# A change to a kernel

A Trainium2 kernel in raw Bass. Each change is traced through the code before it is run; then its result is given, and at the end why.

## The inputs

From the reference program:

~~~python
kernel_name = 'mk_vit_tower_cls_d2_tok_img768_r4_a4e19a'
~~~

The reference program's inputs, by name, type and shape:

~~~text
x: float32 [16, 3, 128, 128]
cls_tok: float32 [1, 1, 192]
L0_tok_ln1_g: float32 [768]
L0_tok_ln1_b: float32 [768]
L0_tok_W: float32 [768, 192]
L0_tok_b: float32 [192]
L0_tok_ln2_g: float32 [192]
L0_tok_ln2_b: float32 [192]
L0_attn_Wq: float32 [192, 192]
L0_attn_Wk: float32 [192, 192]
L0_attn_Wv: float32 [192, 192]
L0_attn_Wo: float32 [192, 192]
L0_ffn_attn_q: float32 [4, 192, 768]
L0_ffn_attn_k: float32 [4, 192, 768]
L0_ffn_attn_v: float32 [4, 192, 768]
L0_ffn_attn_o: float32 [4, 768, 192]
L0_ffn_ffn_wi: float32 [4, 192, 768]
L0_ffn_ffn_wo: float32 [4, 768, 192]
L0_ffn_ln1: float32 [4, 192]
L0_ffn_ln2: float32 [4, 192]
L0_ffn_ln_f: float32 [192]
L0_ffn_rel_emb: float32 [32, 12]
L0_ffn_gate_w: float32 [2, 192, 8]
L0_ffn_moe_w1: float32 [2, 8, 192, 768]
L0_ffn_moe_w2: float32 [2, 8, 768, 192]
L1_attn_sc_token: float32 [1, 196, 192]
L1_attn_W_qkv: float32 [192, 576]
L1_attn_W_proj: float32 [192, 192]
L1_attn_b_proj: float32 [192]
L1_ffn_w_fc_sh: float32 [192, 192]
L1_ffn_w_proj_sh: float32 [192, 192]
L1_ffn_w1: float32 [8, 192, 192]
L1_ffn_w2: float32 [8, 192, 192]
L1_ffn_router_w: float32 [8, 192]
L1_ffn_balance_bias: float32 [8]
~~~

## The kernel

This version passes the check below. Parts that the changes do not touch are left out, as marked.

~~~python
import numpy as np
import concourse.bass as bass
from concourse import mybir
from contextlib import ExitStack
F32 = mybir.dt.float32
U32 = mybir.dt.uint32
ALU = mybir.AluOpType
ACT = mybir.ActivationFunctionType
AX = mybir.AxisListType
ds = bass.ds
IMAGES, SIDE, PATCH, COLORS = 16, 8, 16, 3
D, DP = 192, 96
N = SIDE * SIDE + 1
GI = 4
G = IMAGES // GI
T = GI * N
HEADS, DH, DK = 12, 16, 64
F = 768
FC = F // 128
E = 8
SC = 196
SCH = SC // 2
HB = 6
NBUCKETS, MAX_DISTANCE = 32, 128
def bucket_one_hot():
    rel = np.arange(N - 1, -N, -1)
    nb, exact = NBUCKETS // 2, NBUCKETS // 4
    n = np.abs(rel)
    scale = np.float32(np.log(MAX_DISTANCE / exact))
    large = exact + (np.log(np.maximum(n, 1).astype(np.float32) / np.float32(exact)) / scale
                     * np.float32(nb - exact)).astype(np.int32)
    bucket = (rel > 0) * nb + np.where(n < exact, n, np.minimum(large, nb - 1))
    return (np.arange(NBUCKETS)[:, None] == bucket[None, :]).astype(np.float32)
class Count:
    LEAD = 4
    def __init__(self, sem, per):
        self.sem, self.per = sem, per
    def at(self, step, n):
        return (step + self.LEAD) * self.per + n
def vit_tower(nc, a, out):
    ctx = ExitStack()
    with ctx:
        def sb(name, shape, dt=F32):
            return ctx.enter_context(nc.sbuf_tensor(name, shape, dt))
        def ps(name, shape):
            return ctx.enter_context(nc.psum_tensor(name, shape, F32))
        counts = {}
        def count(name, engine, per=1):
            c = Count(ctx.enter_context(nc.semaphore(name)), per)
            counts.setdefault(engine, []).append(c)
            return c
        def sem(name):
            return ctx.enter_context(nc.semaphore(name))
# ... lines 54 to 70 left out
        kT = sb("kT", [128, FC, T])
        ctxT = qT
        v = sb("v", [N, GI, F])
        P = sb("P", [N, GI, HEADS * N])
        PT = sb("PT", [N, 2, HEADS * N])
        hid = sb("hid", [128, 2, FC, T])
# ... lines 77 to 79 left out
        biasq = sb("biasq", [N, HEADS * N])
        ident = sb("ident", [128, 128])
        ones = sb("ones", [DP, DP])
        eps5 = sb("eps5", [128, 1])
        eps6 = sb("eps6", [128, 1])
        onec = sb("onec", [128, 1])
        sel = sb("sel", [E, E, 128])
        cwT = sb("cwT", [E, T])
        mx = sb("mx", [N, GI, HEADS])
        sm = sb("sm", [N, GI, HEADS])
        lg = sb("lg", [N, GI, E])
        top = sb("top", [N, GI, E])
        idx = sb("idx", [N, GI, E], U32)
# ... lines 93 to 100 left out
        def part(p, *shape):
            n = int(np.prod(shape))
            x = moe[0:p, at[0]:at[0] + n]
            at[0] += n
            assert at[0] <= E * (2 * F + FC * D)
            names = "abcd"[:len(shape)]
            return x.rearrange(f"p ({' '.join(names)}) -> p {' '.join(names)}",
                               **dict(zip(names, shape))) if len(shape) > 1 else x
        X = part(128, COLORS * PATCH, SIDE * PATCH)
# ... lines 110 to 131 left out
        at[0] = 0
        lq = part(DP, 2, 3 * 128)
        lk = part(DP, 2, 3 * 128)
        lv = part(DP, 2, D)
        lp = part(DP, 2, D)
        scT = part(DP, 2, SC)
        ksc = part(128, 3, SC)
        vsc = part(SCH, 2, D)
        bpr = part(DP, 2)
        PL = part(N, 2, HEADS, N + SC)
        PTo = part(N, HEADS, N)
        PTs = part(SCH, HEADS, 2, N)
        m_up = wq, wk, wv, wi
        fup = part(DP, E + 1, 2, D)
        fdn = part(DP, E + 1, 2, D)
        rtr = part(DP, 2, E)
        q3 = qT[:, 0:3, :]
        k3 = kT[:, 0:3, :]
        va = v[:, :, 0:HEADS * (DH + 1)].rearrange("p i (h d) -> p i h d", h=HEADS)
        yc = kT[0:N, 3:5, 0:D]
        cT = xn2
        xg = xn1
        pq = ps("pq", [128, 4, 512])
        pa = [pq[:, 0, :], pq[:, 1, :]]
        pb = [pq[:, 2, :], pq[:, 3, :]]
        py = ps("py", [128, 2, 512])
        pn = ps("pn", [128, 512])
        pc = ps("pc", [128, 512])
        JOBS = [("q", j) for j in range(FC)] + [("k", j) for j in range(FC)]
        JOBS += [("v", i, s) for i in range(GI) for s in range(2)]
        JOBS += [("s", i, s) for i in range(GI) for s in range(2)]
        for i in range(GI):
            JOBS += [("pt", i, 0), ("pt", i, 1)]
            if i:
                JOBS += [("pv", i - 1)]
        JOBS += [("pv", GI - 1), ("o", 0), ("o", 1)]
        def place(h, starts):
            return h % starts * (HEADS // starts) + h // starts
        def by_dve(job):
            return job[0] in "so" or (job[0] == "pt" and job[2] == 1)
        NJ = len(JOBS)
        NJD = sum(by_dve(j) for j in JOBS)
        job_at = {j: k for k, j in enumerate(JOBS)}
        s_const = sem("s_const")
# ... lines 176 to 207 left out
        a_qkv = count("a_qkv", "scalar", 6 + GI)
# ... lines 209 to 213 left out
        a_ri = count("a_ri", "vector", GI)
        a_yn = count("a_yn", "vector", GI)
# ... lines 216 to 256 left out
        b_scv = sem("b_scv")
# ... lines 258 to 260 left out
        b_qkv = count("b_qkv", "scalar", 6 + GI)
# ... lines 262 to 268 left out
        b_yn = count("b_yn", "vector", GI)
        b_yt = count("b_yt", "tensor", GI)
        b_ct = count("b_ct", "scalar", GI)
# ... lines 272 to 287 left out
        def credits(eng, name):
            for c in counts.get(name, []):
                eng.sem_inc(c.sem, c.LEAD * c.per)
        def wait(eng, c, step, n):
            eng.wait_ge(c.sem, c.at(step, n))
        def grp(x, g):
            return x[:, :, ds(g * T, T)]
        def over(x, n):
            return x.unsqueeze(1).broadcast_to([x.shape[0], n, x.shape[1]])
        def norms_before1(t):
            return n_ms.at(0, 0) + (t * 2 - 1 if not (isinstance(t, int) and t == 0) else 0)
        def norms_before2(t):
            return n_ms.at(0, 0) + t * 2 + 2
# ... lines 301 to 344 left out
            def row(name, i):
                return a[name][ds(i, 1), :, :].rearrange("l (c p) n -> p (l c) n", c=2)
            def row128(name, i):
                return a[name][ds(i, 1), :, :].rearrange("l (j p) n -> p (l j) n", p=128)
# ... lines 349 to 383 left out
            for g in range(G):
                wait(sp, r_res, g, 1)
                for c in range(2):
                    sp.dma_start(out[c * DP:(c + 1) * DP, g * T:(g + 1) * T], hT[:, c, g * T:(g + 1) * T]).then_inc(s_out, 16)
            sp.wait_ge(s_out, 16 * 2 * G)
        TW = 16 * 14
        LW = 16 * (4 + 4 + 2 + 2 * E + 1)
        @block.gpsimd
        def _(pool):
            credits(pool, "gpsimd")
            for w in (tq, tk):
                pool.memset(w, 0.0).then_inc(s_const, 1)
            pool.memset(onec[:, :], 1.0).then_inc(s_const, 1)
            pool.memset(ones[:, :], 1.0 / D).then_inc(s_const, 1)
            pool.memset(eps5[:, :], 1e-5).then_inc(s_const, 1)
            pool.memset(eps6[:, :], 1e-6).then_inc(s_const, 1)
            pool.memset(ident[:, :], 0.0).then_inc(s_const, 1)
            pool.memset(sel[:, :, :], 0.0).then_inc(s_const, 1)
            pool.memset(tmask, 0.5).then_inc(s_const, 1)
            pool.memset(v[:, :, :], 1.0).then_inc(s_const, 1)
            pool.iota(iot[:, :, :], [[0, GI], [1, E]], base=0, channel_multiplier=0,
                      allow_small_or_imprecise_dtypes=True).then_inc(s_const, 1)
            pool.wait_ge(s_const, 11)
            pool.affine_select(out=ident[:, :], in_=ident[:, :], compare_op=ALU.not_equal, fill=1.0,
                               base=0, pattern=[[-1, 128]], channel_multiplier=1).then_inc(s_const, 1)
            pool.affine_select(out=sel[:, :, :], in_=sel[:, :, :], compare_op=ALU.not_equal, fill=1.0,
                               base=0, pattern=[[-1, E], [0, 128]], channel_multiplier=1).then_inc(s_const, 1)
            pool.affine_select(out=tmask, in_=tmask, compare_op=ALU.is_gt, fill=1.0,
                               base=0, pattern=[[-1, N]], channel_multiplier=1).then_inc(s_const, 1)
            def ln_block(k):
                with pool.Fori(0, G) as g:
                    wait(pool, l_xc, k * G + g, 1)
                    pool.tensor_tensor(sqg[:, :, :], xg[:, :, :], xg[:, :, :], ALU.mult).then_inc(l_sq.sem, 1)
            ln_block(0)
            ln_block(1)
            def n1(t):
                wait(pool, y_used, t - G, 1)
                pool.wait_ge(n_ms.sem, norms_before1(t))
                u = grp(uT, t % G)
                pool.tensor_tensor(sq1[:, :, :], u, u, ALU.mult).then_inc(n_sq.sem, 1)
            def a2(t, g):
                pass
            def a1n2(layer, t, tb, gb, kind):
                if tb is not None:
                    wait(pool, j_dve, tb, NJD)
                    pool.wait_ge(n_ms.sem, norms_before2(tb))
                    pool.tensor_tensor(sqg[:, :, :], grp(uT, gb), grp(uT, gb), ALU.mult).then_inc(n_sq.sem, 1)
                if t is not None and tb is not None:
                    n1(t + 1)
                if t is not None:
                    def norm(i):
                        wait(pool, p_inv, t, i + 1)
                        pi = P[:, i, :].rearrange("p (h k) -> p h k", h=HEADS)
                        pool.tensor_tensor(pi, pi, sm[:, i, :].unsqueeze(2).broadcast_to([N, HEADS, N]),
                                           ALU.mult).then_inc(p_nrm.sem, 1)
                    for i in range(GI):
                        wait(pool, p_max, t, i + 1)
# ... lines 441 to 446 left out
            def b(kind, pair, layer, t, m, g, ta):
                pass
            wait(pool, l_done, 2 * G - 1, 1)
            t5_layers(pool, n1, a2, a1n2, b)
            with pool.Fori(0, G) as g:
                wait(pool, y_used, 4 * G - 1, 1)
                wait(pool, f_ms, g - 1, 1)
                pool.tensor_tensor(sqg[:, :, :], grp(uT, g), grp(uT, g), ALU.mult).then_inc(f_sq.sem, 1)
            wait(pool, y_done, 4 * G - 1, 1)
            for w in (lq, lk):
# ... lines 457 to 459 left out
            with pool.Fori(0, G) as g:
                for e in range(E + 1):
                    hb = hid[0:DP, e % 2, 0:2, :]
                    h2 = hid[0:DP, e % 2, 2:4, :]
                    if e == 0:
                        wait(pool, r_act, g, 2)
                        wait(pool, r_dn, g - 1, E + 1)
                        pool.tensor_tensor(h2, hb, hb, ALU.mult).then_inc(r_sqr.sem, 1)
                    else:
                        wait(pool, r_mul, g, e)
                        pool.tensor_tensor(h2, hb, h2, ALU.mult).then_inc(r_sqr.sem, 1)
        @block.scalar
        def _(act):
            credits(act, "scalar")
            act.wait_ge(s_const, 14)
            act.wait_ge(t_st, SIDE)
            act.activation(rs1, mv1[:, :, 1], ACT.Sqrt, bias=eps5[:, :]).then_inc(t_sd, 1)
            act.wait_ge(s_tw, TW)
            with act.Fori(0, SIDE // 2) as it:
                for par in range(2):
                    w = it * 2 + par
# ... lines 481 to 488 left out
                    wait(act, t_ych, w, 3)
                    act.activation(rs2[:, par:par + 1], mv2[:, par, 1:2], ACT.Sqrt, bias=eps5[:, :]).then_inc(t_ysd.sem, 1)
            def ln_block(k):
                with act.Fori(0, G) as g:
                    wait(act, l_var, k * G + g, 1)
                    act.activation(rn[:, :], pn[0:DP, 0:T], ACT.Sqrt, bias=eps5[0:DP, :]).then_inc(l_sd.sem, 1)
            ln_block(0)
            with act.Fori(0, G) as g:
                for j in range(6):
                    wait(act, a_qk, g, j + 1)
                    if j == 0:
                        wait(act, a_s, g - 1, GI)
                    act.activation((q3 if j < 3 else k3)[:, j % 3, :], pa[j % 2][:, 0:T], ACT.Copy).then_inc(a_qkv.sem, 1)
                for i in range(GI):
                    wait(act, a_v, g, i + 1)
                    act.activation(va[:, i, :, 0:DH], pb[i % 2][0:N, 0:D].rearrange("p (h d) -> p h d", h=HEADS),
                                   ACT.Copy).then_inc(a_qkv.sem, 1)
                for i in range(GI):
                    wait(act, a_s, g, i + 1)
                    act.activation(P[:, i, :].rearrange("p (b x) -> p b x", b=4), pq[0:N, :, 0:3 * N], ACT.Square,
                                   scale=0.25, bias=onec[0:N, :]).then_inc(a_sqr.sem, 1)
                for i in range(GI):
                    wait(act, a_yt, g, i + 1)
                    act.activation(cT[:, :, i * N:(i + 1) * N], pc[0:DP, 0:2 * N].rearrange("p (c n) -> p c n", c=2),
                                   ACT.Copy).then_inc(a_ct.sem, 1)
            ln_block(1)
            def n1(t):
                act.wait_ge(n_ms.sem, norms_before1(t) + 1)
                act.activation(rn[:, :], pn[0:DP, 0:T], ACT.Sqrt, bias=eps6[0:DP, :]).then_inc(n_sd.sem, 1)
            def empty(t, job, dst, src, **kw):
                wait(act, j_full, t, job_at[job] + 1)
                act.activation(dst, src, ACT.Copy).then_inc(j_act.sem, 1)
            def a2(t, g):
                for k in range(job_at[("pt", 0, 0)], NJ):
                    job = JOBS[k]
                    if by_dve(job):
                        continue
                    i = job[1]
                    if job[0] == "pt":
                        empty(t, job, PT[:, i % 2, 0:HB * N], pa[k % 2][0:N, 0:HB * N])
                    else:
                        empty(t, job, ctxT[:, :, i * N:(i + 1) * N],
                              pa[k % 2][:, 0:HB * N].rearrange("p (j n) -> p j n", j=FC))
            def relus(t, ks, kind, m):
                for k in ks:
                    if k == 0:
                        wait(act, y_done, t - 1, 1)
                    wait(act, u_full[kind], m, k + 1)
                    act.activation(hid[:, 0, k, :], pb[k % 2][:, 0:T], ACT.Relu).then_inc(h_act[kind].sem, 1)
            def a1n2(layer, t, tb, gb, kind):
                if t is not None:
# ... lines 540 to 542 left out
                if tb is not None:
                    act.wait_ge(n_ms.sem, norms_before2(tb) + 1)
                    act.activation(rn[:, :], pn[0:DP, 0:T], ACT.Sqrt, bias=eps6[0:DP, :]).then_inc(n_sd.sem, 1)
                if t is not None:
                    for i in range(GI):
# ... lines 548 to 550 left out
            def b(kind, pair, layer, t, m, g, ta):
# ... lines 552 to 558 left out
                if kind == 1:
                    wait(act, g_ch, m, 7)
                    act.activation(gw[:, :, 1:2], gw[:, :, 0:1], ACT.Exp).then_inc(g_exp.sem, 1)
                    for e in range(1, E + 1):
                        if e >= 2:
                            wait(act, d_done, m, e - 1)
                        for k in range(FC):
                            wait(act, u_full[1], m, e * FC + k + 1)
                            act.activation(hid[:, e % 2, k, :], pb[k % 2][:, 0:T], ACT.Gelu).then_inc(h_act[1].sem, 1)
            def exp(t, i):
                wait(act, p_sub, t, i + 1)
                act.activation(P[:, i, :], P[:, i, :], ACT.Exp).then_inc(p_exp.sem, 1)
            def a1n2_first(layer, t, tb, gb, kind):
                a1n2(layer, t, tb, gb, kind)
                if tb is None:
                    for i in range(GI):
                        exp(t, i)
            t5_layers(act, n1, a2, a1n2_first, b)
            with act.Fori(0, G) as g:
                wait(act, f_ms, g, 1)
                wait(act, f_res, g - 1, 1)
                act.activation(rn[:, :], pn[0:DP, 0:T], ACT.Sqrt, bias=eps6[0:DP, :]).then_inc(f_sd.sem, 1)
            ln_block(2)
            for j in range(3):
                act.wait_ge(b_sc, j + 1)
                act.activation(ksc[:, j, :], pa[j % 2][:, 0:SC], ACT.Copy).then_inc(b_scv, 1)
            for j in range(2):
                act.wait_ge(b_sc, 4 + j)
                act.activation(vsc[:, j, :], pb[j % 2][0:SCH, 0:D], ACT.Copy).then_inc(b_scv, 1)
            with act.Fori(0, G) as g:
                for j in range(6):
                    wait(act, b_qk, g, j + 1)
                    act.activation((q3 if j < 3 else k3)[:, j % 3, :], pa[j % 2][:, 0:T], ACT.Copy,
                                   scale=DH ** -0.5 if j < 3 else 1.0).then_inc(b_qkv.sem, 1)
                for i in range(GI):
                    wait(act, b_v, g, i + 1)
                    act.activation(v[:, i, 0:D], pb[i % 2][0:N, 0:D], ACT.Copy).then_inc(b_qkv.sem, 1)
                def exps(i, s):
                    wait(act, b_mx, g, HB * i + s + 1)
                    if s == 0:
                        wait(act, b_pt, g, HB * max(0, i - 1))
                    for h in (2 * s, 2 * s + 1):
                        last = act.activation(PL[:, i % 2, h, :], pq[0:N, h % 4, 0:N + SC], ACT.Exp, bias=mx[:, i, h:h + 1],
                                              accum_out=sm[:, i, h:h + 1])
                    last.then_inc(b_ex.sem, 1)
                def empty_ct(i):
                    wait(act, b_yt, g, i + 1)
                    act.activation(cT[:, :, i * N:(i + 1) * N], pc[0:DP, 0:2 * N].rearrange("p (c n) -> p c n", c=2),
                                   ACT.Copy).then_inc(b_ct.sem, 1)
                for s in range(HB):
                    exps(0, s)
                for i in range(GI):
                    for s in range(HB):
                        if i + 1 < GI:
# ... lines 613 to 617 left out
            with act.Fori(0, G) as g:
                wait(act, r_log, g, 1)
                act.activation(lg[:, :, :].rearrange("p i e -> p (i e)"), pn[0:N, 0:GI * E], ACT.Sigmoid).then_inc(r_sig.sem, 1)
                for e in range(E + 1):
                    wait(act, r_sqr, g, e - 1) if e >= 2 else wait(act, r_sqr, g - 1, E + 1)
                    for k in range(2):
                        wait(act, r_up, g, 2 * e + k + 1)
                        act.activation(hid[0:DP, e % 2, k, :], pb[k][0:DP, 0:T], ACT.Relu).then_inc(r_act.sem, 1)
        @block.vector
        def _(dve):
            credits(dve, "vector")
            nlink = [0]
            def link(ins, c, step, fixed=False):
                nlink[0] += 1
                ins.then_inc(c.sem, 1)
                wait(dve, c, step, nlink[0])
                if fixed:
                    dve.sem_inc(s_held, 1)
# ... lines 636 to 643 left out
            dve.wait_ge(t_sd, 1)
            dve.reciprocal(rs1, rs1).then_inc(t_rs, 1)
            dve.wait_ge(t_rs, 1)
            dve.wait_ge(s_tw, TW)
            with dve.Fori(0, SIDE // 2) as it:
                for par in range(2):
                    w = it * 2 + par
                    wait(dve, t_tr, w - 2, 2)
                    dve.tensor_scalar(xnt[:, par, :].rearrange("p (r q) -> p r q", q=PATCH),
                                      X[:, :, ds(w * PATCH, PATCH)],
                                      mv1[:, ds(w, 1), 0:1].rearrange("p a b -> p (a b)"), rs1[:, ds(w, 1)],
                                      ALU.subtract, ALU.mult).then_inc(t_xn.sem, 1)
                    nlink[0] = 0
                    wait(dve, t_y, w, 1)
# ... lines 658 to 662 left out
                    dve.tensor_scalar(ynt[:, par, :], ytk[:, par, :], mv2[:, par, 0:1], rs2[:, par:par + 1],
                                      ALU.subtract, ALU.mult).then_inc(t_yn.sem, 1)
                    wait(dve, t_yt, w, 1)
                    for c in range(2):
# ... lines 667 to 683 left out
            def ln_block(k):
                with dve.Fori(0, G) as g:
                    s = k * G + g
                    wait(dve, l_mean, s, 1)
                    wait(dve, l_done, s - 1, 1)
                    dve.tensor_tensor(xg[:, :, :], grp(hT, g), over(pn[0:DP, 0:T], 2), ALU.subtract).then_inc(l_xc.sem, 1)
                    wait(dve, l_sd, s, 1)
                    dve.reciprocal(rn[:, :], rn[:, :]).then_inc(l_inv.sem, 1)
                    wait(dve, l_inv, s, 1)
                    dve.tensor_tensor(grp(uT, g), xg[:, :, :], over(rn[:, :], 2), ALU.mult).then_inc(l_done.sem, 1)
            dve.wait_ge(t_cls, 1)
            ln_block(0)
            dve.wait_ge(s_const, 14)
            with dve.Fori(0, G) as g:
                wait(dve, a_v, g - 1, GI)
                wait(dve, l_done, G - 1, 1)
                dve.tensor_copy(xg[:, :, :], grp(uT, g)).then_inc(a_xg.sem, 1)
                for i in range(GI):
                    wait(dve, a_sqr, g, i + 1)
                    p = P[:, i, :].rearrange("p (h n) -> p h n", h=HEADS)
                    dve.scalar_tensor_tensor(p, p, 1.0, over(tmask, HEADS), ALU.add, ALU.mult).then_inc(a_a.sem, 1)
                for i in range(GI):
                    wait(dve, a_y, g, i + 1)
                    y = pb[i % 2][0:N, 0:HEADS * (DH + 1)].rearrange("p (h d) -> p h d", h=HEADS)
                    r = sm[:, i, :]
                    dve.reciprocal(r.unsqueeze(2), y[:, :, DH:DH + 1]).then_inc(a_ri.sem, 1)
                    wait(dve, a_ri, g, i + 1)
                    if i >= 2:
                        wait(dve, a_yt, g, i - 1)
                    dve.tensor_tensor(yc[:, i % 2, :].rearrange("p (h d) -> p h d", h=HEADS), y[:, :, 0:DH],
                                      r.unsqueeze(2).broadcast_to([N, HEADS, DH]), ALU.mult).then_inc(a_yn.sem, 1)
                wait(dve, a_o, g, 1)
                dve.tensor_tensor(grp(hT, g), grp(hT, g), py[0:DP, :, 0:T], ALU.add).then_inc(a_res.sem, 1)
            wait(dve, a_res, G - 1, 1)
            ln_block(1)
            def norm(dst, which, g, layer, nth, signal):
                dve.wait_ge(n_sd.sem, nth)
                dve.reciprocal(rn[:, :], rn[:, :]).then_inc(n_inv.sem, 1)
                dve.wait_ge(n_inv.sem, nth)
                for c in range(2):
                    last = dve.scalar_tensor_tensor(dst[:, c, :], uT[:, c, ds(g * T, T)],
                                                    lnw[:, ds(layer, 1), which, c],
                                                    rn[:, :], ALU.mult, ALU.mult)
                last.then_inc(signal.sem, 1)
            def n1(t):
                wait(dve, j_full, t - 1, job_at[("v", GI - 1, 1)] + 1)
                norm(xn1, 0, t % G, t // G, norms_before1(t) + 1, n_x1)
            def a2(t, g):
                for i in range(GI):
                    k = job_at[("pt", i, 1)]
                    wait(dve, j_full, t, k + 1)
                    dve.tensor_copy(PT[:, i % 2, HB * N:], pa[k % 2][0:N, 0:HB * N]).then_inc(j_dve.sem, 1)
                for c in range(2):
                    k = job_at[("o", c)]
                    wait(dve, j_full, t, k + 1)
                    u = uT[:, c, ds(g * T, T)]
                    dve.tensor_tensor(u, u, pa[k % 2][0:DP, 0:T], ALU.add).then_inc(j_dve.sem, 1)
            def a1n2(layer, t, tb, gb, kind):
                if tb is not None:
# ... lines 743 to 745 left out
                if t is not None:
                    def total(i):
                        wait(dve, p_exp, t, i + 1)
                        dve.reduce_sum(sm[:, i, :], P[:, i, :].rearrange("p (h k) -> p h k", h=HEADS), AX.X).then_inc(p_sum.sem, 1)
                        wait(dve, p_sum, t, i + 1)
                        dve.reciprocal(sm[:, i, :], sm[:, i, :]).then_inc(p_inv.sem, 1)
                    wait(dve, j_full, t - 1, NJ)
                    for i in range(GI):
# ... lines 754 to 790 left out
            def top2(link, src):
                for i in range(GI):
                    last = dve.max(top[:, i, :], src[:, i, :])
                link(last, fixed=True)
                for i in range(GI):
                    last = dve.max_index(idx[:, i, :], top[:, i, :], src[:, i, :])
                link(last)
                link(dve.tensor_copy(idf[:, :, :], idx[:, :, :]))
                link(dve.tensor_tensor(m1[:, :, :], iot[:, :, :], idf[:, :, 0:1].broadcast_to([N, GI, E]), ALU.is_equal))
                link(dve.tensor_tensor(m2[:, :, :], iot[:, :, :], idf[:, :, 1:2].broadcast_to([N, GI, E]), ALU.is_equal))
# ... lines 801 to 815 left out
            with dve.Fori(0, G) as g:
# ... lines 817 to 819 left out
                def maxima(i, s):
                    wait(dve, b_s, g, HB * i + s + 1)
                    b = 2 * (s % 2)
                    dve.tensor_reduce(mx[:, i, 2 * s:2 * s + 2], pq[0:N, b:b + 2, 0:N + SC], AX.X, ALU.max,
                                      negate=True).then_inc(b_mx.sem, 1)
                for s in range(HB):
                    maxima(0, s)
                for i in range(GI):
                    wait(dve, b_y, g, i)
                    for s in range(HB):
# ... lines 830 to 835 left out
                        else:
                            src, dst = py[0:N, s % 2, 0:HB * N], PTo[:, HB * (s - 4):HB * (s - 3), :]
                            dst = dst.rearrange("p h n -> p (h n)")
                        dve.tensor_copy(dst, src).then_inc(b_pe.sem, 1)
                    wait(dve, b_ex, g, HB * (i + 1))
                    dve.reciprocal(sm[:, i, :], sm[:, i, :]).then_inc(b_ri.sem, 1)
                    wait(dve, b_ri, g, i + 1)
                    wait(dve, b_y, g, i + 1)
                    wait(dve, b_yt, g, max(0, i - 1))
                    dve.tensor_tensor(yc[:, i % 2, :].rearrange("p (h d) -> p h d", h=HEADS),
                                      pn[0:N, 0:D].rearrange("p (h d) -> p h d", h=HEADS),
                                      sm[:, i, :].unsqueeze(2).broadcast_to([N, HEADS, DH]), ALU.mult).then_inc(b_yn.sem, 1)
                wait(dve, b_o, g, 1)
                for c in range(2):
                    h = hT[:, c, ds(g * T, T)]
                    dve.scalar_tensor_tensor(h, py[0:DP, c, 0:T], bpr[:, c:c + 1], h, ALU.add, ALU.add).then_inc(b_res.sem, 1)
            wait(dve, b_res, G - 1, 2)
            ln_block(3)
            with dve.Fori(0, G) as g:
# ... lines 855 to 867 left out
                assert nlink[0] == r_ch.per, nlink
                dve.tensor_tensor(cw[:, :, :], m1[:, :, :], gw[:, :, 1:2].broadcast_to([N, GI, E]), ALU.mult).then_inc(r_cw.sem, 1)
                wait(dve, r_cwt, g, 1)
                dve.tensor_copy(cwT[:, :], pn[0:E, 0:T]).then_inc(r_cws.sem, 1)
                for e in range(1, E + 1):
                    hb = hid[0:DP, e % 2, 0:2, :]
# ... lines 874 to 876 left out
                    if e >= 2:
                        wait(dve, r_dn, g, e - 1)
                    dve.tensor_tensor(h2, hb, over(pc[0:DP, 0:T], 2), ALU.mult).then_inc(r_mul.sem, 1)
                wait(dve, r_dn, g, E + 1)
                dve.tensor_tensor(grp(hT, g), grp(hT, g), py[0:DP, :, 0:T], ALU.add).then_inc(r_res.sem, 1)
        @block.tensor
        def _(pe):
            credits(pe, "tensor")
            def mm2(dst, lhs, rhs):
                for c in range(2):
                    last = pe.matmul(dst, lhs(c), rhs(c), start=c == 0, stop=c == 1)
                return last
            pe.wait_ge(s_const, 14)
            pe.wait_ge(s_tw, TW)
            with pe.Fori(0, SIDE // 2) as it:
                for par in range(2):
                    w = it * 2 + par
                    wait(pe, t_xn, w, 1)
                    for half in range(2):
# ... lines 896 to 917 left out
            def ln_block(k):
                with pe.Fori(0, G) as g:
                    s = k * G + g
                    wait(pe, l_sd, s - 1, 1)
                    mm2(pn[0:DP, 0:T], lambda c: ones[:, :], lambda c: hT[:, c, ds(g * T, T)]).then_inc(l_mean.sem, 1)
                    wait(pe, l_sq, s, 1)
                    mm2(pn[0:DP, 0:T], lambda c: ones[:, :], lambda c: sqg[:, c, :]).then_inc(l_var.sem, 1)
            pe.wait_ge(t_cls, 1)
            ln_block(0)
            pe.wait_ge(s_aw, 16 * 6)
            pe.wait_ge(t_bev, 4)
            with pe.Fori(0, G) as g:
                wait(pe, a_xg, g, 1)
                for j in range(6):
                    if j < 2:
                        wait(pe, a_sqr, g - 1, GI)
                    else:
                        wait(pe, a_qkv, g, j - 1)
                    w = tq if j < 3 else tk
                    mm2(pa[j % 2][:, 0:T], lambda c: w[:, c, (j % 3) * 128:(j % 3 + 1) * 128],
                        lambda c: xg[:, c, :]).then_inc(a_qk.sem, 1)
                for i in range(GI):
                    if i < 2:
                        wait(pe, a_yn, g - 1, GI)
                    else:
                        wait(pe, a_qkv, g, 6 + i - 1)
                    mm2(pb[i % 2][0:N, 0:D], lambda c: xg[:, c, i * N:(i + 1) * N], lambda c: tv[:, c, :]).then_inc(a_v.sem, 1)
                wait(pe, a_qkv, g, 6 + GI)
                for i in range(GI):
                    wait(pe, a_sqr, g, i)
                    for h in range(HEADS):
                        r = 32 * (h % 4)
                        last = pe.matmul(pq[0:N, h % 4, h // 4 * N:(h // 4 + 1) * N],
                                         k3[r:r + DH, h // 4, i * N:(i + 1) * N],
                                         q3[r:r + DH, h // 4, i * N:(i + 1) * N], start=True, stop=True)
                    last.then_inc(a_s.sem, 1)
                wait(pe, a_sqr, g, GI)
                for i in range(GI):
                    wait(pe, a_a, g, i + 1)
                    if i >= 2:
                        wait(pe, a_yn, g, i - 1)
                    for h in range(HEADS):
                        last = pe.matmul(pb[i % 2][0:N, h * (DH + 1):(h + 1) * (DH + 1)], P[:, i, place(h, 4) * N:(place(h, 4) + 1) * N],
                                         va[:, i, h, :], start=True, stop=True)
                    last.then_inc(a_y.sem, 1)
                for i in range(GI):
                    wait(pe, a_yn, g, i + 1)
                    wait(pe, a_ct, g, i)
                    for c in range(2):
                        last = pe.transpose(pc[0:DP, c * N:(c + 1) * N], yc[:, i % 2, c * DP:(c + 1) * DP], ident[0:N, 0:N])
# ... lines 968 to 975 left out
            def n1(t):
                pe.wait_ge(n_sq.sem, norms_before1(t) + 1)
                pe.wait_ge(n_sd.sem, norms_before1(t))
                mm2(pn[0:DP, 0:T], lambda c: ones[:, :], lambda c: sq1[:, c, :]).then_inc(n_ms.sem, 1)
            def bank_free(t, k):
                step, kk = (t, k - 2) if k >= 2 else (t - 1, NJ + k - 2)
                mine = by_dve(JOBS[kk])
                n = sum(by_dve(j) == mine for j in JOBS[:kk + 1])
                wait(pe, j_dve if mine else j_act, step, n)
            def a2(t, g):
                for k in range(job_at[("pt", 0, 0)], NJ):
# ... lines 987 to 1031 left out
            def scores(t, i):
                wait(pe, j_act, t, 2 * FC)
                for s in range(2):
                    k = job_at[("s", i, s)]
                    bank_free(t, k)
                    for hh in range(HB):
                        h = 2 * hh + s
                        r = DK * s
                        last = pe.matmul(pa[k % 2][0:N, hh * N:(hh + 1) * N],
                                         qT[r:r + DK, h // 2, i * N:(i + 1) * N],
                                         kT[r:r + DK, h // 2, i * N:(i + 1) * N], start=True, stop=True)
                    last.then_inc(j_full.sem, 1)
            def b(kind, pair, layer, t, m, g, ta):
# ... lines 1045 to 1058 left out
                def down(e, experts):
                    w = wf[:, :, :] if e == 0 else w2[:, e - 1]
                    for o in range(2):
                        for k in range(FC):
                            last = pe.matmul(py[0:DP, o, 0:T], w[:, k, o * DP:(o + 1) * DP], hid[:, e % 2, k, :],
                                             start=e == 0 and k == 0, stop=e == experts and k == FC - 1)
                    return last
# ... lines 1066 to 1088 left out
                for e in range(1, E + 1):
                    pe.matmul(pc[:, 0:T], sel[:, e - 1, :], cwT[:, :], start=True, stop=True).then_inc(c_full.sem, 1)
                    if e < E:
                        up(e + 1)
                    wait(pe, h_mul, m, 2 * e)
                    last = down(e, E)
                    last.then_inc((d_done if e < E else y_done).sem, 1)
            wait(pe, l_sd, 2 * G - 1, 1)
            t5_layers(pe, n1, a2, a1n2, b)
            with pe.Fori(0, G) as g:
                wait(pe, f_sq, g, 1)
                wait(pe, f_sd, g - 1, 1)
                mm2(pn[0:DP, 0:T], lambda c: ones[:, :], lambda c: sqg[:, c, :]).then_inc(f_ms.sem, 1)
            wait(pe, f_res, G - 1, 1)
            wait(pe, f_sd, G - 1, 1)
            ln_block(2)
            pe.wait_ge(s_lw, LW)
            for j in range(3):
                if j == 2:
                    pe.wait_ge(b_scv, 1)
                mm2(pa[j % 2][:, 0:SC], lambda c: lk[:, c, j * 128:(j + 1) * 128], lambda c: scT[:, c, :]).then_inc(b_sc, 1)
            for j in range(2):
                mm2(pb[j][0:SCH, 0:D], lambda c: scT[:, c, j * SCH:(j + 1) * SCH], lambda c: lv[:, c, :]).then_inc(b_sc, 1)
            pe.wait_ge(b_scv, 5)
            with pe.Fori(0, G) as g:
                wait(pe, b_xg, g, 1)
                for j in range(6):
                    if j < 2:
                        wait(pe, b_ex, g - 1, HB * GI)
                    else:
                        wait(pe, b_qkv, g, j - 1)
                    w = lq if j < 3 else lk
                    mm2(pa[j % 2][:, 0:T], lambda c: w[:, c, (j % 3) * 128:(j % 3 + 1) * 128],
                        lambda c: xg[:, c, :]).then_inc(b_qk.sem, 1)
                for i in range(GI):
                    if i >= 2:
                        wait(pe, b_qkv, g, 6 + i - 1)
                    mm2(pb[i % 2][0:N, 0:D], lambda c: xg[:, c, i * N:(i + 1) * N], lambda c: lv[:, c, :]).then_inc(b_v.sem, 1)
                wait(pe, b_qkv, g, 6 + GI)
                def two_scores(i, s):
                    if HB * i + s >= 2:
                        wait(pe, b_ex, g, HB * i + s - 1)
                    for h in (2 * s, 2 * s + 1):
                        r = 32 * (h % 4)
                        q = q3[r:r + DH, h // 4, i * N:(i + 1) * N]
                        pe.matmul(pq[0:N, h % 4, 0:N], q, k3[r:r + DH, h // 4, i * N:(i + 1) * N], start=True, stop=True)
                        last = pe.matmul(pq[0:N, h % 4, N:N + SC], q, ksc[r:r + DH, h // 4, :], start=True, stop=True)
                    last.then_inc(b_s.sem, 1)
                def transpose_ctx(i):
                    wait(pe, b_yn, g, i + 1)
                    wait(pe, b_ct, g, i)
                    for c in range(2):
                        last = pe.transpose(pc[0:DP, c * N:(c + 1) * N], yc[:, i % 2, c * DP:(c + 1) * DP], ident[0:N, 0:N])
                    last.then_inc(b_yt.sem, 1)
                for s in range(HB):
                    two_scores(0, s)
                for i in range(GI):
                    for s in range(HB):
                        if i + 1 < GI:
# ... lines 1148 to 1160 left out
                        else:
                            for k in range(HB):
                                last = pe.transpose(py[0:N, s % 2, k * N:(k + 1) * N], PL[:, i % 2, HB * (s - 4) + k, 0:N], ident[0:N, 0:N])
                        last.then_inc(b_pt.sem, 1)
                    wait(pe, b_pe, g, HB * (i + 1))
                    wait(pe, b_yn, g, i)
                    for h in range(HEADS):
                        dst = pn[0:N, h * DH:(h + 1) * DH]
                        pe.matmul(dst, PTo[:, h, :], v[:, i, h * DH:(h + 1) * DH], start=True, stop=False)
                        for j in range(2):
                            last = pe.matmul(dst, PTs[:, h, j, :], vsc[:, j, h * DH:(h + 1) * DH], start=False, stop=j == 1)
                    last.then_inc(b_y.sem, 1)
                transpose_ctx(GI - 1)
                wait(pe, b_ct, g, GI)
                for o in range(2):
                    last = mm2(py[0:DP, o, 0:T], lambda c: lp[:, c, o * DP:(o + 1) * DP], lambda c: cT[:, c, :])
                last.then_inc(b_o.sem, 1)
# ... lines 1178 to 1180 left out
            with pe.Fori(0, G) as g:
# ... lines 1182 to 1186 left out
                def up(e):
                    for k in range(2):
                        if e:
                            wait(pe, r_act, g, 2 * e + k - 1)
                        mm2(pb[k][0:DP, 0:T], lambda c: fup[:, e, c, k * DP:(k + 1) * DP],
                            lambda c: xg[:, c, :]).then_inc(r_up.sem, 1)
                def down(e):
                    for o in range(2):
                        for c in range(2):
                            last = pe.matmul(py[0:DP, o, 0:T], fdn[:, e, c, o * DP:(o + 1) * DP], hid[0:DP, e % 2, 2 + c, :],
                                             start=e == 0 and c == 0, stop=e == E and c == 1)
                    last.then_inc(r_dn.sem, 1)
# ... lines 1199 to 1208 left out
                for e in range(1, E + 1):
                    if e == 1:
                        wait(pe, r_mul, g - 1, E)
                    pe.matmul(pc[:, 0:T], sel[:, e - 1, :], cwT[:, :], start=True, stop=True).then_inc(r_c.sem, 1)
                    if e < E:
                        up(e + 1)
                    wait(pe, r_sqr, g, e + 1)
                    down(e)
_AS_THEY_ARE = [
# ... lines 1218 to 1222 left out
def kernel(**inputs):
# ... lines 1224 to 1242 left out
    a = {n[3:]: nc.dram_tensor(n, x.shape, _mybir.dt.from_np(x.dtype), kind="ExternalInput").ap()
         for n, x in arrays.items()}
    out = nc.dram_tensor("out_T", (D, IMAGES * N), F32, kind="ExternalOutput").ap()
# ... lines 1246 to 1249 left out
~~~

## The check

Each version is built for the chip and then run in the instruction-level simulator with its race detector on. The run must end, and the outputs must be finite and agree with the reference within bounds. A version can fail by a data race, a semaphore race, a deadlock, NaN or inf, wrong values, a read of memory that it has not written, or a refusal by the build. The simulator fills memory that was never written with NaN and refuses most reads of bytes that still belong to an earlier tile.

## Change 1, to the kernel above

~~~diff
--- before.py
+++ after.py
@@ -83,6 +83,7 @@
         eps5 = sb("eps5", [128, 1])
         eps6 = sb("eps6", [128, 1])
         onec = sb("onec", [128, 1])
+        parity = sb("parity", [128, 2])
         sel = sb("sel", [E, E, 128])
         cwT = sb("cwT", [E, T])
         mx = sb("mx", [N, GI, HEADS])
@@ -135,7 +136,7 @@
         lv = part(DP, 2, D)
         lp = part(DP, 2, D)
         scT = part(DP, 2, SC)
-        ksc = part(128, 3, SC)
+        ksc = part(128, 2, 3, SC)
         vsc = part(SCH, 2, D)
         bpr = part(DP, 2)
         PL = part(N, 2, HEADS, N + SC)
@@ -146,8 +147,8 @@
         fdn = part(DP, E + 1, 2, D)
         rtr = part(DP, 2, E)
         q3 = qT[:, 0:3, :]
-        k3 = kT[:, 0:3, :]
-        va = v[:, :, 0:HEADS * (DH + 1)].rearrange("p i (h d) -> p i h d", h=HEADS)
+        kz = hid[:, :, 0:3, :]
+        va = v[:, :, 0:4 * 64].rearrange("p i (a x) -> p i a x", a=4)
         yc = kT[0:N, 3:5, 0:D]
         cT = xn2
         xg = xn1
@@ -155,8 +156,11 @@
         pa = [pq[:, 0, :], pq[:, 1, :]]
         pb = [pq[:, 2, :], pq[:, 3, :]]
         py = ps("py", [128, 2, 512])
-        pn = ps("pn", [128, 512])
-        pc = ps("pc", [128, 512])
+        pnc = ps("pnc", [128, 2, 512])
+        pn, pc = pnc[:, 0, :], pnc[:, 1, :]
+        pv_taylor = [pq[0:N, 2 * b:2 * b + 2, :].rearrange("p b x -> p (b x)") for b in range(2)]
+        pv_shared = pnc[0:N, :, :].rearrange("p b x -> p (b x)")
+        ctx_at = 256
         JOBS = [("q", j) for j in range(FC)] + [("k", j) for j in range(FC)]
         JOBS += [("v", i, s) for i in range(GI) for s in range(2)]
         JOBS += [("s", i, s) for i in range(GI) for s in range(2)]
@@ -387,6 +391,7 @@
                     sp.dma_start(out[c * DP:(c + 1) * DP, g * T:(g + 1) * T], hT[:, c, g * T:(g + 1) * T]).then_inc(s_out, 16)
             sp.wait_ge(s_out, 16 * 2 * G)
         TW = 16 * 14
+        CONSTS = 19
         LW = 16 * (4 + 4 + 2 + 2 * E + 1)
         @block.gpsimd
         def _(pool):
@@ -394,6 +399,7 @@
             for w in (tq, tk):
                 pool.memset(w, 0.0).then_inc(s_const, 1)
             pool.memset(onec[:, :], 1.0).then_inc(s_const, 1)
+            pool.memset(parity[:, :], 0.0).then_inc(s_const, 1)
             pool.memset(ones[:, :], 1.0 / D).then_inc(s_const, 1)
             pool.memset(eps5[:, :], 1e-5).then_inc(s_const, 1)
             pool.memset(eps6[:, :], 1e-6).then_inc(s_const, 1)
@@ -403,7 +409,10 @@
             pool.memset(v[:, :, :], 1.0).then_inc(s_const, 1)
             pool.iota(iot[:, :, :], [[0, GI], [1, E]], base=0, channel_multiplier=0,
                       allow_small_or_imprecise_dtypes=True).then_inc(s_const, 1)
-            pool.wait_ge(s_const, 11)
+            pool.wait_ge(s_const, 12)
+            for slot in range(4):
+                pool.memset(parity[32 * slot:32 * slot + 32, slot % 2:slot % 2 + 1], 1.0).then_inc(s_const, 1)
+            pool.wait_ge(s_const, 16)
             pool.affine_select(out=ident[:, :], in_=ident[:, :], compare_op=ALU.not_equal, fill=1.0,
                                base=0, pattern=[[-1, 128]], channel_multiplier=1).then_inc(s_const, 1)
             pool.affine_select(out=sel[:, :, :], in_=sel[:, :, :], compare_op=ALU.not_equal, fill=1.0,
@@ -471,7 +480,7 @@
         @block.scalar
         def _(act):
             credits(act, "scalar")
-            act.wait_ge(s_const, 14)
+            act.wait_ge(s_const, CONSTS)
             act.wait_ge(t_st, SIDE)
             act.activation(rs1, mv1[:, :, 1], ACT.Sqrt, bias=eps5[:, :]).then_inc(t_sd, 1)
             act.wait_ge(s_tw, TW)
@@ -498,10 +507,15 @@
                     wait(act, a_qk, g, j + 1)
                     if j == 0:
                         wait(act, a_s, g - 1, GI)
-                    act.activation((q3 if j < 3 else k3)[:, j % 3, :], pa[j % 2][:, 0:T], ACT.Copy).then_inc(a_qkv.sem, 1)
+                    if j < 3:
+                        last = act.activation(q3[:, j, :], pa[j % 2][:, 0:T], ACT.Copy)
+                    else:
+                        for par in range(2):
+                            last = act.activation(kz[:, par, j - 3, :], pa[j % 2][:, 0:T], ACT.Copy, scale=parity[:, par:par + 1])
+                    last.then_inc(a_qkv.sem, 1)
                 for i in range(GI):
                     wait(act, a_v, g, i + 1)
-                    act.activation(va[:, i, :, 0:DH], pb[i % 2][0:N, 0:D].rearrange("p (h d) -> p h d", h=HEADS),
+                    act.activation(va[:, i, :, 0:3 * DH], pb[i % 2][0:N, 0:D].rearrange("p (a x) -> p a x", a=4),
                                    ACT.Copy).then_inc(a_qkv.sem, 1)
                 for i in range(GI):
                     wait(act, a_s, g, i + 1)
@@ -581,15 +595,21 @@
             ln_block(2)
             for j in range(3):
                 act.wait_ge(b_sc, j + 1)
-                act.activation(ksc[:, j, :], pa[j % 2][:, 0:SC], ACT.Copy).then_inc(b_scv, 1)
+                for par in range(2):
+                    last = act.activation(ksc[:, par, j, :], pa[j % 2][:, 0:SC], ACT.Copy, scale=parity[:, par:par + 1])
+                last.then_inc(b_scv, 1)
             for j in range(2):
                 act.wait_ge(b_sc, 4 + j)
                 act.activation(vsc[:, j, :], pb[j % 2][0:SCH, 0:D], ACT.Copy).then_inc(b_scv, 1)
             with act.Fori(0, G) as g:
                 for j in range(6):
                     wait(act, b_qk, g, j + 1)
-                    act.activation((q3 if j < 3 else k3)[:, j % 3, :], pa[j % 2][:, 0:T], ACT.Copy,
-                                   scale=DH ** -0.5 if j < 3 else 1.0).then_inc(b_qkv.sem, 1)
+                    if j < 3:
+                        last = act.activation(q3[:, j, :], pa[j % 2][:, 0:T], ACT.Copy, scale=DH ** -0.5)
+                    else:
+                        for par in range(2):
+                            last = act.activation(kz[:, par, j - 3, :], pa[j % 2][:, 0:T], ACT.Copy, scale=parity[:, par:par + 1])
+                    last.then_inc(b_qkv.sem, 1)
                 for i in range(GI):
                     wait(act, b_v, g, i + 1)
                     act.activation(v[:, i, 0:D], pb[i % 2][0:N, 0:D], ACT.Copy).then_inc(b_qkv.sem, 1)
@@ -603,7 +623,7 @@
                     last.then_inc(b_ex.sem, 1)
                 def empty_ct(i):
                     wait(act, b_yt, g, i + 1)
-                    act.activation(cT[:, :, i * N:(i + 1) * N], pc[0:DP, 0:2 * N].rearrange("p (c n) -> p c n", c=2),
+                    act.activation(cT[:, :, i * N:(i + 1) * N], pc[0:DP, ctx_at:ctx_at + 2 * N].rearrange("p (c n) -> p c n", c=2),
                                    ACT.Copy).then_inc(b_ct.sem, 1)
                 for s in range(HB):
                     exps(0, s)
@@ -691,9 +711,16 @@
                     dve.reciprocal(rn[:, :], rn[:, :]).then_inc(l_inv.sem, 1)
                     wait(dve, l_inv, s, 1)
                     dve.tensor_tensor(grp(uT, g), xg[:, :, :], over(rn[:, :], 2), ALU.mult).then_inc(l_done.sem, 1)
+            def own_heads(i, y, n):
+                for a0 in range(0, HEADS, n):
+                    last = dve.tensor_tensor(
+                        yc[:, i % 2, a0 * DH:(a0 + n) * DH].rearrange("p (h d) -> p h d", h=n),
+                        y[:, a0 * 64:a0 * 64 + n * (64 + DH)].rearrange("p (h x) -> p h x", x=64 + DH)[:, :, 0:DH],
+                        sm[:, i, a0:a0 + n].unsqueeze(2).broadcast_to([N, n, DH]), ALU.mult)
+                return last
             dve.wait_ge(t_cls, 1)
             ln_block(0)
-            dve.wait_ge(s_const, 14)
+            dve.wait_ge(s_const, CONSTS)
             with dve.Fori(0, G) as g:
                 wait(dve, a_v, g - 1, GI)
                 wait(dve, l_done, G - 1, 1)
@@ -704,14 +731,14 @@
                     dve.scalar_tensor_tensor(p, p, 1.0, over(tmask, HEADS), ALU.add, ALU.mult).then_inc(a_a.sem, 1)
                 for i in range(GI):
                     wait(dve, a_y, g, i + 1)
-                    y = pb[i % 2][0:N, 0:HEADS * (DH + 1)].rearrange("p (h d) -> p h d", h=HEADS)
+                    y = pv_taylor[i % 2]
                     r = sm[:, i, :]
-                    dve.reciprocal(r.unsqueeze(2), y[:, :, DH:DH + 1]).then_inc(a_ri.sem, 1)
+                    dve.reciprocal(r.unsqueeze(2), y[:, 0:HEADS * 64].rearrange("p (h x) -> p h x", x=64)[:, :, 3 * DH:3 * DH + 1]
+                                   ).then_inc(a_ri.sem, 1)
                     wait(dve, a_ri, g, i + 1)
                     if i >= 2:
                         wait(dve, a_yt, g, i - 1)
-                    dve.tensor_tensor(yc[:, i % 2, :].rearrange("p (h d) -> p h d", h=HEADS), y[:, :, 0:DH],
-                                      r.unsqueeze(2).broadcast_to([N, HEADS, DH]), ALU.mult).then_inc(a_yn.sem, 1)
+                    own_heads(i, y, 3).then_inc(a_yn.sem, 1)
                 wait(dve, a_o, g, 1)
                 dve.tensor_tensor(grp(hT, g), grp(hT, g), py[0:DP, :, 0:T], ALU.add).then_inc(a_res.sem, 1)
             wait(dve, a_res, G - 1, 1)
@@ -842,9 +869,7 @@
                     wait(dve, b_ri, g, i + 1)
                     wait(dve, b_y, g, i + 1)
                     wait(dve, b_yt, g, max(0, i - 1))
-                    dve.tensor_tensor(yc[:, i % 2, :].rearrange("p (h d) -> p h d", h=HEADS),
-                                      pn[0:N, 0:D].rearrange("p (h d) -> p h d", h=HEADS),
-                                      sm[:, i, :].unsqueeze(2).broadcast_to([N, HEADS, DH]), ALU.mult).then_inc(b_yn.sem, 1)
+                    own_heads(i, pv_shared, 4).then_inc(b_yn.sem, 1)
                 wait(dve, b_o, g, 1)
                 for c in range(2):
                     h = hT[:, c, ds(g * T, T)]
@@ -886,7 +911,7 @@
                 for c in range(2):
                     last = pe.matmul(dst, lhs(c), rhs(c), start=c == 0, stop=c == 1)
                 return last
-            pe.wait_ge(s_const, 14)
+            pe.wait_ge(s_const, CONSTS)
             pe.wait_ge(s_tw, TW)
             with pe.Fori(0, SIDE // 2) as it:
                 for par in range(2):
@@ -946,10 +971,10 @@
                 for i in range(GI):
                     wait(pe, a_sqr, g, i)
                     for h in range(HEADS):
-                        r = 32 * (h % 4)
+                        r = 64 * (h % 4 // 2)
                         last = pe.matmul(pq[0:N, h % 4, h // 4 * N:(h // 4 + 1) * N],
-                                         k3[r:r + DH, h // 4, i * N:(i + 1) * N],
-                                         q3[r:r + DH, h // 4, i * N:(i + 1) * N], start=True, stop=True)
+                                         kz[r:r + 64, h % 2, h // 4, i * N:(i + 1) * N],
+                                         q3[r:r + 64, h // 4, i * N:(i + 1) * N], start=True, stop=True)
                     last.then_inc(a_s.sem, 1)
                 wait(pe, a_sqr, g, GI)
                 for i in range(GI):
@@ -957,8 +982,8 @@
                     if i >= 2:
                         wait(pe, a_yn, g, i - 1)
                     for h in range(HEADS):
-                        last = pe.matmul(pb[i % 2][0:N, h * (DH + 1):(h + 1) * (DH + 1)], P[:, i, place(h, 4) * N:(place(h, 4) + 1) * N],
-                                         va[:, i, h, :], start=True, stop=True)
+                        last = pe.matmul(pv_taylor[i % 2][:, h * 64:(h + 1) * 64], P[:, i, place(h, 4) * N:(place(h, 4) + 1) * N],
+                                         va[:, i, h // 3, :], start=True, stop=True)
                     last.then_inc(a_y.sem, 1)
                 for i in range(GI):
                     wait(pe, a_yn, g, i + 1)
@@ -1129,16 +1154,16 @@
                     if HB * i + s >= 2:
                         wait(pe, b_ex, g, HB * i + s - 1)
                     for h in (2 * s, 2 * s + 1):
-                        r = 32 * (h % 4)
-                        q = q3[r:r + DH, h // 4, i * N:(i + 1) * N]
-                        pe.matmul(pq[0:N, h % 4, 0:N], q, k3[r:r + DH, h // 4, i * N:(i + 1) * N], start=True, stop=True)
-                        last = pe.matmul(pq[0:N, h % 4, N:N + SC], q, ksc[r:r + DH, h // 4, :], start=True, stop=True)
+                        r = 64 * (h % 4 // 2)
+                        q = q3[r:r + 64, h // 4, i * N:(i + 1) * N]
+                        pe.matmul(pq[0:N, h % 4, 0:N], q, kz[r:r + 64, h % 2, h // 4, i * N:(i + 1) * N], start=True, stop=True)
+                        last = pe.matmul(pq[0:N, h % 4, N:N + SC], q, ksc[r:r + 64, h % 2, h // 4, :], start=True, stop=True)
                     last.then_inc(b_s.sem, 1)
                 def transpose_ctx(i):
                     wait(pe, b_yn, g, i + 1)
                     wait(pe, b_ct, g, i)
                     for c in range(2):
-                        last = pe.transpose(pc[0:DP, c * N:(c + 1) * N], yc[:, i % 2, c * DP:(c + 1) * DP], ident[0:N, 0:N])
+                        last = pe.transpose(pc[0:DP, ctx_at + c * N:ctx_at + (c + 1) * N], yc[:, i % 2, c * DP:(c + 1) * DP], ident[0:N, 0:N])
                     last.then_inc(b_yt.sem, 1)
                 for s in range(HB):
                     two_scores(0, s)
@@ -1164,11 +1189,13 @@
                         last.then_inc(b_pt.sem, 1)
                     wait(pe, b_pe, g, HB * (i + 1))
                     wait(pe, b_yn, g, i)
+                    wait(pe, b_ct, g, i)
                     for h in range(HEADS):
-                        dst = pn[0:N, h * DH:(h + 1) * DH]
-                        pe.matmul(dst, PTo[:, h, :], v[:, i, h * DH:(h + 1) * DH], start=True, stop=False)
+                        dst = pv_shared[:, h * 64:(h + 1) * 64]
+                        four = slice(h // 4 * 64, h // 4 * 64 + 64)
+                        pe.matmul(dst, PTo[:, h, :], v[:, i, four], start=True, stop=False)
                         for j in range(2):
-                            last = pe.matmul(dst, PTs[:, h, j, :], vsc[:, j, h * DH:(h + 1) * DH], start=False, stop=j == 1)
+                            last = pe.matmul(dst, PTs[:, h, j, :], vsc[:, j, four], start=False, stop=j == 1)
                     last.then_inc(b_y.sem, 1)
                 transpose_ctx(GI - 1)
                 wait(pe, b_ct, g, GI)
~~~

### Trace

1. The hunks in order.
- `parity` [128, 2] is new in SBUF.
- `ksc` doubles to (128, 2, 3, SC) inside `moe`.
- `k3` (in `kT`) becomes `kz = hid[:, :, 0:3, :]`; `va` becomes 4 groups of 64 columns.
- `pn`, `pc` become banks 0, 1 of `pnc`; `pv_taylor[b]` spans `pq` banks 2b, 2b+1; `pv_shared` spans both `pnc` banks; `ctx_at = 256`.
- `CONSTS = 19`; GpSimd memsets of `parity`, with `s_const` waits 12 and 16.
- ScalarE: `s_const` wait; K copied twice with `scale=parity`; V copied 48 wide per group; `ksc` and block-b K likewise; `empty_ct` reads `pc` at 256.
- VectorE: `own_heads`; the reciprocal reads column 48 of each 64 block.
- TensorE: 64-row scores; PV into `pv_taylor`/`pv_shared`; transposes at `ctx_at`; new wait on `b_ct`.

2. `s_const`. Before the first wait: tq, tk, onec, parity, ones, eps5, eps6, ident, sel, tmask, v, iota = 12. Four slot memsets give 16, three `affine_select` give 19. Each threshold is the full total at that point, and the wait at 12 puts the zero fill ahead of the ones. Slot starts are 0, 32, 64, 96.

3. Is a `[128,1]` scale legal on `ACT.Copy`? The Trainium skill, "ScalarE: Activation LUTs", states that scale may be a per-partition pointer operand. It does not say how the builder treats that for Copy; a refusal risk remains. `parity` is written before `act.wait_ge(s_const, CONSTS)` passes.

4. Score values. Head h sits at partitions 32*(h%4). For h=1: r=0, `kz[0:64, 1, 0]` has rows 0–31 times 0 and rows 32–63 times 1, so only head 1 contributes. For h=2: r=64, par 0 keeps slot 2. For h=11: r=64, par 1 keeps slot 3, chunk 2. The padding rows 16–31 of a slot now enter the product. `tq`, `tk` are zeroed by the printed memset, and `for w in (lq, lk):` begins a similar loop whose body is left out. All 128 partitions of `q3` and `kz` are written by the ScalarE copies from `pa[..][:, 0:T]`. Bank h%4: banks 0, 1 take row tile 0 and banks 2, 3 take row tile 64, so no bank receives two row tiles.

5. `kz` in `hid`. Block a: the next K write in group g follows `wait(act, a_s, g - 1, GI)`, which covers the score reads. Block b: ScalarE has itself waited, through `b_mx`, for all scores of g−1. The earlier `hid` users end before `ln_block(2)`. The later `r_act` writes follow `ln_block(3)`, after `b_res`. Both K copies come before the one increment on the same FIFO queue, and `a_qkv` still counts 6+GI.

6. Block-a values. `va[:, i, a, 0:48]` holds heads 3a..3a+2; columns 48–63 keep the 1.0 of the `v` memset. Head h writes columns 64h..64h+63; h=7 ends at 512, h=8 starts the second bank, so no output crosses a bank. Column 48 of each block is the row sum. `own_heads` n=3: a0=0 reads at 0, 80, 160, which is 64h+16(h%3). a0=9 slices 576..816 ≤ 1024 and reads 576, 656, 736. The values agree.

7. Block-a banks within a group. PV now uses banks 0–1 for i=0, 2 and banks 2–3 for i=1, 3. `wait(pe, a_sqr, g, GI)` clears all score reads; `wait(pe, a_yn, g, i - 1)` at i=2 asks for count 1, the end of image 0's reads. At i=3 it asks for 2, which covers image 1.

8. Across groups: banks 0–1 (`pa`) are now read by VectorE in `own_heads(2, ...)`, and the next group's `mm2(pa[j % 2]...)` for j<2 waits only on `a_xg` g and `a_sqr` g−1. Is that read covered? TensorE in group g−1 already ran `wait(pe, a_yn, g, i + 1)` for i up to 3 in its transpose loop, so count 4 was seen before the loop closes. VectorE also issues the `a_xg` copy after all its `own_heads`. The reciprocal's read is waited on through `a_ri`. This suspicion ends at that wait.

9. Block-b values. `four` for h=5 is 64..128, holding heads 4–7, with head 5 at offset 16. `own_heads` n=4, a0=4: reads 256, 336, 416, 496 = 64h+16(h%4). a0=8: slice 512..832, last read 752..768. The groups run one after another; a later `start=True` clears bits only, after the earlier head's group has finished.

10. Block-b `pc` bank. PV heads 8–11 write `pc` columns 0..256, partitions 0–64. The transposes write columns 256..386, partitions 0–95. The bytes are disjoint, the bank is shared. The Trainium skill, "PSUM — Partial Sum Buffer", warns that two engines on one bank and quadrant collide even on disjoint columns, so each pair needs an order.
- PV(i) against ScalarE `empty_ct(i-1)`: the new `wait(pe, b_ct, g, i)`.
- PV(i) against `own_heads(i-1)`: `wait(pe, b_yn, g, i)`.
- `own_heads(i)` against `empty_ct(i-1)`: `b_y` i+1 comes after PV(i), which came after `b_ct` i.
- `transpose_ctx(i)` against `own_heads(i)`: `wait(pe, b_yn, g, i + 1)`.
- `empty_ct(i)` waits `b_yt` i+1, behind that transpose; `own_heads(i+1)` is behind PV(i+1), behind `b_ct` i+1.
- Next group, i=0: count 0 equals the previous group's 4, already waited for by `wait(pe, b_ct, g, GI)`.

11. Can the new `b_ct` wait deadlock? At i=1 TensorE needs `empty_ct(0)`, which needs `transpose_ctx(0)` issued ahead of PV(1). The calls for i<3 lie in left-out lines (613–617, 1148–1160). What is printed: only `transpose_ctx(GI - 1)` follows the loop, and the left-out TensorE lines lie inside the `s` loop, ahead of the PV block. ScalarE's `exps(i+1, s)` wait `b_pt` at HB*i and `b_mx`, which come from TensorE work of the `s` loops of iterations i−1 and i, also ahead of PV(i). No printed ScalarE wait names `b_y`. The exact position of `empty_ct` cannot be confirmed from the printed lines.

12. Space. PSUM: 4+2+2 = 8 banks, as before. `moe` words from `at[0] = 0`: 768+768+384+384+392+1176+384+2 = 4258; PL 2·12·261 = 6264; PTo 780; PTs 1560; fup, fdn 3456 each; rtr 16. Total 19790 ≤ 8·(1536+1152) = 21504, so the assert holds. Later parts shift by 588 words, into bytes that held expert weights; GpSimd reaches its `lq`, `lk` loop after `y_done` at 4G−1, and the loading waits are left out. `parity` adds 8 bytes per partition.

13. Weighing. Counts, indices and values agree, and every new bank sharing found has a printed wait. The riskiest new access is the PV write of heads 8–11 into the `pc` bank while ScalarE empties the transposed context there; `wait(pe, b_ct, g, i)` closes it. Left open are the pointer scale on Copy and the placement of `empty_ct`. The forecast is a pass.

Verdict before the run: it passes the check (chance of passing: 73 in 100).

### Result

The version passed the check.

## Why change 1 passed

A near version failed with a data race:

~~~text
PsumBankConflict: PSUM bank conflict (core 0): PE WRITE(pnc) and the earlier Activation READ(pnc) both use PSUM bank 7, partitions 0-31, and nothing orders them: the earlier instruction is Activation instruction #1262 and engine PE is only synchronized with Activation instructions through #1261.
Prior Instruction I-2317 : ACT Activation wait:S[b_yt]>=R[Activation_tmp_2178] out=[dt.float32@xn2_set+130:[[520, 96], [260, 2], [1, 65]]] in=[dt.float32@pnc_set+768:[[1024, 96], [1, 130]], 0, 1, 0] func=ActivationFunctionType.Copy  update:S[b_ct]++1
[cut]
~~~

From that version to this one:

~~~diff
--- before.py
+++ after.py
@@ -1190,4 +1190,5 @@
                     wait(pe, b_pe, g, HB * (i + 1))
                     wait(pe, b_yn, g, i)
+                    wait(pe, b_ct, g, i)
                     for h in range(HEADS):
                         dst = pv_shared[:, h * 64:(h + 1) * 64]
~~~

The weakest place is the `pc` half of `pnc` in the attention block of the `b_*` semaphores. Head h of the PV product now writes `pv_shared[:, h * 64:(h + 1) * 64]`. Heads 8 to 11 therefore land at words 512 to 768, which are `pc` columns 0 to 256. ScalarE's `empty_ct` reads `pc[0:DP, ctx_at:ctx_at + 2 * N]`, words 768 to 898, the `pnc_set+768` with 130 columns in the message. The bytes are disjoint and the bank is shared. The rule comes from the Trainium skill, "PSUM — Partial Sum Buffer": two engines on one bank and quadrant collide even on disjoint columns. The message applies the same rule.

Before the change, PV wrote only `pn[0:N, h * DH:(h + 1) * DH]`, another bank, so no such order was needed. In the near version the waits directly before the PV matmuls were only those on `b_pe` and `b_yn`, both VectorE counts. The read named in the message writes `xn2_set+130`, which is `cT` for image 2 (2·65). The unordered write is likely the PV of image 3; the message as cut does not name it. `wait(pe, b_ct, g, i)` at i=3 asks for count 3, the end of that copy. Both accesses stand in the passing version, ordered by this wait. On the chip: not run.

The trace in hindsight. The deciding step was 10: it saw that the bank is shared despite disjoint columns and named `wait(pe, b_ct, g, i)` as the order between PV(i) and `empty_ct(i-1)`. The `moe` sum recounts to 19790 of 21504, the shift to 588 words, and `s_const` to 12, 16, 19.

Steps 4, 5, 11 and 12 rested partly on left-out lines: the zeroing of `lq` and `lk`, the earlier users of `hid`, the position of `empty_ct`, and the weight loads. The pass settles for the build and the simulator that `scale=parity` on Copy is accepted and that the new wait does not deadlock. The trace named no second fault.

To carry over. When a change widens a matmul output so that it spills into a PSUM bank that another engine reads, list every reader of that bank, not of those columns. For each reader, find what orders it, such as a TensorE wait on that reader's own count or on the count of a later compute instruction of its engine, or a chain that passes through either.
